# A change to a kernel

A Trainium2 kernel in raw Bass. Each change is traced through the code before it is run; then its result is given, and at the end why.

## The inputs

From the reference program:

~~~python
kernel_name = 'mk_decoder_preln_d4_seqx_r8_e8f1c8'
~~~

The reference program's inputs, by name, type and shape:

~~~text
x: float32 [4, 512, 128]
ctx_1024: float32 [4, 32, 128]
L0_attn_W_kv: float32 [128, 32]
L0_attn_g_kv: float32 [32]
L0_attn_W_kdec: float32 [32, 128]
L0_attn_W_vdec: float32 [32, 128]
L0_attn_W_q: float32 [128, 64]
L0_attn_W_qdec: float32 [64, 128]
L0_attn_W_krope: float32 [128, 512]
L0_attn_W_qrope: float32 [64, 512]
L0_attn_W_o: float32 [128, 128]
L0_xattn_Wq: float32 [128, 128]
L0_xattn_bq: float32 [128]
L0_xattn_Wk: float32 [128, 128]
L0_xattn_bk: float32 [128]
L0_xattn_Wv: float32 [128, 128]
L0_xattn_bv: float32 [128]
L0_xattn_Wo: float32 [128, 128]
L0_xattn_bo: float32 [128]
L0_ffn_rms_weight: float32 [128]
L0_ffn_gate_w: float32 [8, 128]
L0_ffn_w1: float32 [8, 448, 128]
L0_ffn_w2: float32 [8, 128, 448]
L0_ffn_w3: float32 [8, 448, 128]
L1_attn_Wq: float32 [128, 128]
L1_attn_Wk: float32 [128, 128]
L1_attn_Wv: float32 [128, 128]
L1_attn_Wo: float32 [128, 128]
L1_xattn_Wq: float32 [128, 128]
L1_xattn_bq: float32 [128]
L1_xattn_Wk: float32 [128, 128]
L1_xattn_bk: float32 [128]
L1_xattn_Wv: float32 [128, 128]
L1_xattn_bv: float32 [128]
L1_xattn_Wo: float32 [128, 128]
L1_xattn_bo: float32 [128]
L1_ffn_gate_w: float32 [128, 64]
L1_ffn_shared_gate_w: float32 [128, 1]
L1_ffn_shared_gate_up_w: float32 [128, 512]
L1_ffn_shared_down_w: float32 [256, 128]
L1_ffn_expert_gate_up_w: float32 [64, 128, 128]
L1_ffn_expert_down_w: float32 [64, 64, 128]
L2_attn_w_q: float32 [128, 128]
L2_attn_w_k: float32 [128, 128]
L2_attn_w_v: float32 [128, 128]
L2_attn_w_o: float32 [128, 128]
L2_attn_rel_emb: float32 [65, 8]
L2_ffn_gate_w: float32 [128, 8]
L2_ffn_gate_b: float32 [8]
L2_ffn_w1: float32 [8, 128, 512]
L2_ffn_b1: float32 [8, 512]
L2_ffn_w2: float32 [8, 512, 128]
L2_ffn_b2: float32 [8, 128]
L2_ffn_ws1: float32 [128, 512]
L2_ffn_bs1: float32 [512]
L2_ffn_ws2: float32 [512, 128]
L2_ffn_bs2: float32 [128]
L3_attn_wq: float32 [128, 64]
L3_attn_wk: float32 [128, 64]
L3_attn_wv: float32 [128, 64]
L3_attn_fcq_w: float32 [64, 1024]
L3_attn_fcq_b: float32 [1024]
L3_attn_fck_w: float32 [64, 1024]
L3_attn_fck_b: float32 [1024]
L3_attn_fcv_w: float32 [64, 1024]
L3_attn_fcv_b: float32 [1024]
L3_attn_fco_w: float32 [1024, 128]
L3_attn_fco_b: float32 [128]
L3_xattn_Wq: float32 [128, 128]
L3_xattn_bq: float32 [128]
L3_xattn_Wk: float32 [128, 128]
L3_xattn_bk: float32 [128]
L3_xattn_Wv: float32 [128, 128]
L3_xattn_bv: float32 [128]
L3_xattn_Wo: float32 [128, 128]
L3_xattn_bo: float32 [128]
L3_ffn_router_w: float32 [16, 128]
L3_ffn_bias: float32 [16]
L3_ffn_gate_w: float32 [16, 128, 128]
L3_ffn_up_w: float32 [16, 128, 128]
L3_ffn_down_w: float32 [16, 128, 128]
L3_ffn_sh_gate_w: float32 [128, 256]
L3_ffn_sh_up_w: float32 [128, 256]
L3_ffn_sh_down_w: float32 [256, 128]
~~~

## The kernel

This version passes the check below. Parts that the changes do not touch are left out, as marked.

~~~python
import numpy as np
import concourse.bass as bass
from concourse import mybir
from contextlib import ExitStack
F32 = mybir.dt.float32
BF16 = mybir.dt.bfloat16
F32R = mybir.dt.float32r
ALU = mybir.AluOpType
ACT = mybir.ActivationFunctionType
AX = mybir.AxisListType
B, S, D, H, M = 4, 512, 128, 16, 32
T = B * S
NC = 4
NEG = -1.0e30
class Pack:
    def __init__(self):
        self.at, self.n = {}, 0
# ... lines 18 to 90 left out
        for part in range(2):
# ... lines 92 to 155 left out
    E = a["L2_attn_rel_emb"]
# ... lines 157 to 165 left out
    b1 = np.concatenate([a["L2_ffn_b1"].reshape(32, 128), a["L2_ffn_bs1"].reshape(4, 128)], 0).T
# ... lines 167 to 199 left out
    up = np.concatenate([a["L2_ffn_w1"].transpose(1, 0, 2).reshape(128, 32, 128), a["L2_ffn_ws1"].reshape(128, 4, 128)], 1)
# ... lines 201 to 216 left out
    def __init__(self, sem, step=1):
        self.sem, self.step, self.n, self.at = sem, step, 0, {}
    def up(self, key):
        self.n += self.step
        assert self.at.get(key, self.n) == self.n, key
        self.at[key] = self.n
        return self.sem, self.step
# ... lines 224 to 235 left out
    def then_inc(self, sem, n):
        return self
class Eng:
    def __init__(self, e):
        self.e, self.seen = e, {}
    def wait_ge(self, sem, v):
        if self.e is not None and self.seen.get(sem.name, 0) < v:
            self.e.wait_ge(sem, v)
            self.seen[sem.name] = v
    def matmul(self, o, l, r, start=True, stop=True):
        return self.e.matmul(o, l, r, start=start, stop=stop) if self.e else Unwritten()
    def transpose(self, o, i, identity):
        n = i.shape[0]
        return self.e.transpose(o, i, identity[0:n, 0:n]) if self.e else Unwritten()
    def activation(self, o, i, f, bias=0.0, scale=1.0, accum=None):
        if not self.e:
            return Unwritten()
        if accum is None:
            return self.e.activation(o, i, f, bias=bias, scale=scale)
        return self.e.activation(o, i, f, bias=bias, scale=scale, accum_out=accum)
    def tt(self, o, a, b, op):
        return self.e.tensor_tensor(o, a, b, op) if self.e else Unwritten()
# ... lines 258 to 265 left out
    def copy(self, o, i):
        return self.e.tensor_copy(o, i) if self.e else Unwritten()
    def reduce(self, o, i, op, neg=False):
        return self.e.tensor_reduce(o, i, AX.X, op, negate=neg) if self.e else Unwritten()
# ... lines 270 to 283 left out
    def memset(self, o, v):
        return self.e.memset(o, v) if self.e else Unwritten()
    def max8(self, o, i):
        return self.e.max(o, i) if self.e else Unwritten()
    def match_replace(self, o, to_replace, values, imm):
        if not self.e:
            return Unwritten()
        return self.e.match_replace(out=o, in_to_replace=to_replace, in_values=values, imm_value=imm)
    def dma_start(self, o, i):
        return self.e.dma_start(o, i) if self.e else Unwritten()
# ... lines 294 to 296 left out
    def __init__(self, items):
        self.items, self.taken, self.of, self.before = items, [], {}, {}
    def take(self, key):
        n = len(self.taken)
        self.of[key] = self.items[n % len(self.items)]
        self.before[key] = self.taken[n - len(self.items)] if n >= len(self.items) else None
# ... lines 303 to 307 left out
    def __init__(self, items):
        super().__init__(items)
        self.last, self.out, self.turn, self.at = [None] * len(items), [False] * len(items), 0, {}
# ... lines 311 to 316 left out
        self.of[key], self.before[key], self.last[i], self.out[i] = self.items[i], self.last[i], key, True
# ... lines 318 to 322 left out
        for what, i in order:
# ... lines 324 to 327 left out
def view(ap, *dims):
    return bass.AP(ap.tensor, ap.offset, [list(ap.ap[0])] + [list(x) for x in dims])
def R(ap):
    return ap.bitcast(F32R)
def ch(c):
    return slice(c * 512, (c + 1) * 512)
def tile(c):
    return slice(c * 128, (c + 1) * 128)
class Stage:
    def __init__(self, tag):
        self.tag = tag
    def pe(self, e):
        pass
    def act(self, e):
        pass
    def dve(self, e):
        pass
    def pool(self, e):
        pass
    def sp(self, e):
        pass
class Kit:
    def __init__(self, nc, ins, ctx):
        self.nc, self.ins, self.ctx = nc, ins, ctx
# ... lines 352 to 354 left out
        self.xT = self.sb("xT_sb", T)
        self.lnT = self.sb("lnT_sb", T)
# ... lines 357 to 360 left out
        self.fw = self.sb("fw_sb", self.FN)
# ... lines 362 to 368 left out
        self.banks = ctx.enter_context(nc.psum_tensor("ps", [128, 8 * 512], F32))
        self.ps = [self.banks[:, ch(i)] for i in range(8)]
        self.areas = 0
        self.summed = self.event("summed")
        self.exped = self.event("exped")
        self.made_a = self.event("made_a")
        self.maxed = self.event("maxed")
        self.made_v = self.event("made_v")
        self.made_g = self.event("made_g")
        self.ended = self.event("ended")
        self.weights = [self.event(f"w{i}", 16) for i in range(4)]
        self.ffn = [self.event(f"f{i}", 16) for i in range(4)]
    def event(self, name, step=1):
        s = self.signals[name] = Signal(self.ctx.enter_context(self.nc.semaphore("s_" + name)), step)
        return s
    def sb(self, name, cols, dt=F32, rows=128):
        return self.ctx.enter_context(self.nc.sbuf_tensor(name, [rows, cols], dt))
    def dram(self, name, shape, dt=F32):
        return self.nc.dram_tensor("scr_" + name, shape, dt).ap()
    def cst(self, name):
        at, r, c = self.C.at[name]
        return self.wc[0:r, at:at + c]
    def wt(self, l, name, a=0, b=None):
        at, r, c = self.L[l].at[name]
        return self.wr[l % 2][0:r, at + a:at + (c if b is None else b)]
# ... lines 394 to 396 left out
        self.parts, self.np, self.nr = None, 0, parts
# ... lines 398 to 410 left out
    def skip(self, n):
        self.seg[0][1] = n
    def get(self, cols, rows=128):
# ... lines 414 to 418 left out
    def ring(self, n, cols, rows=128):
        return Slots([self.get(cols, rows) for _ in range(n)])
    def parting(self, n, cols):
        return Slots([self.part(cols) for _ in range(n)])
class Norm(Stage):
    def __init__(self, k, tag):
        super().__init__(tag)
        self.k = k
        A = Area(k)
        self.xc, self.sq, self.r = A.get(T), A.get(T), A.get(16)
    def pe(self, e):
        k, t = self.k, self.tag
        for c in range(NC):
            e.matmul(k.ps[c][:, :], k.cst("mean"), k.xT[:, ch(c)]).then_inc(*k.summed.up((t, "mean", c)))
        self.roots_pe(e)
    def roots_pe(self, e):
        k, t, sq = self.k, self.tag, self.sq
# ... lines 436 to 442 left out
                ins = e.matmul(k.ps[c][:, tile(i)], sq[:, tile(4 * c + i)], k.cst("id"))
# ... lines 444 to 472 left out
    def __init__(self, k, tag, hT, sq, r):
        Stage.__init__(self, tag)
        self.k, self.hT, self.sq, self.r = k, hT, sq, r
    def pe(self, e):
        self.roots_pe(e)
    def act(self, e):
        k, t = self.k, self.tag
        for c in range(NC):
            e.activation(self.sq[:, ch(c)], k.lnT[:, ch(c)], ACT.Square).then_inc(*k.made_a.up((t, "square", c)))
        self.roots_act(e, "eps6")
# ... lines 483 to 493 left out
        A = Area(k)
        self.kT, self.c4, self.Kb, self.Vb = A.get(128), A.get(512), A.get(2048), A.get(2048)
        self.Q, self.P, self.PT = A.ring(2, 512), A.ring(6, 512), A.ring(3, 512)
        self.O, self.st = A.ring(2, 512), A.ring(6, 64)
        ps = k.ps
        self.Sb, self.Tb, self.Ob, self.Mb = Slots([ps[0], ps[1]]), Slots([ps[2], ps[3]]), Slots([ps[4], ps[5]]), Slots([ps[6], ps[7]])
# ... lines 500 to 502 left out
        self.order = [("query", 0)]
# ... lines 504 to 545 left out
        for what, i in self.order:
# ... lines 547 to 559 left out
                    ins = e.transpose(self.Tb[i][:, tile(c)], self.P[i][:, tile(c)], k.cst("id"))
# ... lines 561 to 580 left out
        for what, i in self.order:
# ... lines 582 to 607 left out
        for what, i in self.order:
# ... lines 609 to 633 left out
        for what, i in self.order:
# ... lines 635 to 643 left out
        A = Area(k)
# ... lines 645 to 649 left out
        self.Mb = [k.ps[6], k.ps[7]]
# ... lines 651 to 654 left out
        Mb = self.Mb
# ... lines 656 to 664 left out
                ins = e.matmul(X[:, tile(a)], k.cst("ones")[0:1, :], k.wt(1, "xbv"), start=False)
# ... lines 666 to 768 left out
    def __init__(self, k, tag):
        super().__init__(tag)
        self.k = k
        A = Area(k)
        self.a = [A.get(512, rows=32) for _ in range(2)]
# ... lines 774 to 780 left out
            e.matmul(k.ps[2 + b % 2][:, :], k.ctxF[:, tile(b)], self.a[b % 2]).then_inc(*k.summed.up((t, "output", b)))
# ... lines 782 to 787 left out
    def dve(self, e):
        k, t = self.k, self.tag
        for b in range(B):
            e.wait_ge(*k.summed[t, "output", b])
            e.tt(k.xT[:, ch(b)], k.xT[:, ch(b)], k.ps[2 + b % 2][:, :], ALU.add).then_inc(*k.made_v.up((t, "output", b)))
# ... lines 793 to 800 left out
    def sp(self, e):
        for raw, (name, _) in zip(self.raw, self.tabs):
            e.dma_start(raw, self.k.ins[name]).then_inc(*self.picks.up("all" if name == self.tabs[-1][0] else name))
# ... lines 804 to 809 left out
    def __init__(self, k, tag, l, nJ, nR, by_query, causal, lag):
        super().__init__(tag)
        self.k, self.l, self.nJ, self.nR, self.by_query, self.causal, self.lag = k, l, nJ, nR, by_query, causal, lag
        self.order = []
        self.obias, self.rel = None, None
    def buffers(self, A):
        ps = self.k.ps
        self.Sb, self.Tb, self.Ob, self.Mb = Slots(ps[0:3]), Slots(ps[3:5]), Slots(ps[5:6]), Banks(ps[6:8])
# ... lines 818 to 820 left out
    shared = {"wide": "scaled", "output": "added"}
# ... lines 822 to 828 left out
        order, nJ, nR = self.order, self.nJ, self.nR
        LAG, PVLAG = self.lag
        batches = [(b, r, cb) for b in range(B) for r in range(nR) for cb in range(4)]
        bg, pend, pvq, n = [], [], [], [0]
        def step():
            for x in list(bg):
                if next(x, bg) is bg:
                    bg.remove(x)
# ... lines 837 to 909 left out
        k, t, W = self.k, self.tag, 128 // self.nJ
        self.begin_pe(e)
        for what, i in self.order:
# ... lines 913 to 924 left out
                    ins = e.transpose(self.Tb[i][:, tile(kt)], self.P[i][:, tile(kt)], k.cst("id"))
# ... lines 926 to 948 left out
                    ins = e.matmul(X[:, tile(c)], self.wide[:, tile(c)], k.cst("id"))
# ... lines 950 to 965 left out
        for what, i in self.order:
# ... lines 967 to 995 left out
        ins = e.activation(o, i, ACT.Copy) if made is k.made_a else e.copy(o, i)
# ... lines 997 to 1000 left out
        turns, W = 0, 128 // self.nJ
        before = None
        for what, i in self.order:
# ... lines 1004 to 1041 left out
        for what, i in self.order:
# ... lines 1043 to 1050 left out
        self.shared = self.shared | {"turn": "turn read", "sine": "sine read", "value": "value", "stack": "stack read", "near": "near",
                                     "weights": "weights", "near values": "near values", "near output": "near output"}
        A = Area(k, (k.fw, 0, k.FN), (k.wr[1], 2560, k.WR[1]), parts=11264)
# ... lines 1054 to 1130 left out
        if what in ("turn", "sine", "value", "stack", "near", "weights", "near values", "near output"):
            self.free(e, name)
            X = self.Mb[name]
        if what in ("turn", "sine"):
# ... lines 1135 to 1139 left out
                ins = e.matmul(X[:, tile(c)], k.cst("ones")[0:1, :], k.wt(2, "e0r"), start=False)
# ... lines 1141 to 1146 left out
        elif what in ("near", "weights", "near values", "near output"):
# ... lines 1148 to 1167 left out
        X = self.Mb["stack", i][:, :]
        ins = e.activation(o, X, ACT.Copy) if made is k.made_a else e.copy(o, X)
# ... lines 1170 to 1205 left out
        elif what in ("near", "weights", "near output"):
# ... lines 1207 to 1234 left out
        for what, i in self.order:
# ... lines 1236 to 1252 left out
        self.R, self.PS = A.get(512), A.ring(2, 512)
# ... lines 1254 to 1260 left out
        for what in ("weights", "near values", "near output"):
# ... lines 1262 to 1269 left out
        lo = 32 if qt == 0 else 0
# ... lines 1271 to 1317 left out
                ins = e.transpose(X[:, tile(c)], self.PS[i][:, tile(c)], k.cst("id"))
# ... lines 1319 to 1411 left out
class Turned(Stage):
# ... lines 1413 to 1595 left out
    def both_pe(self, e, u, v):
# ... lines 1597 to 1613 left out
        for n in range(max(len(terms) for _, terms, _, _, _ in work)):
            for X, terms, mask, key, old in work:
                if n < len(terms):
                    if n == 0 and old is not None:
                        e.wait_ge(*k.exped[old])
                    last = n == len(terms) - 1 and not self.causal
# ... lines 1620 to 1627 left out
    def fill_pe(self, e, u, X):
        k, (count, every) = self.k, self.fill
        if (u[2] * self.nP + u[3]) % every == 0:
            for _ in range(count):
                e.matmul(X[:, 0:512], k.idb[:, :], view(k.cmb[:, :], [0, 4], [1, 128]))
# ... lines 1633 to 1685 left out
    def dve(self, e):
# ... lines 1687 to 1689 left out
        for what, i in self.order:
            if what == "both":
# ... lines 1692 to 1695 left out
                M = self.M[b, g]
# ... lines 1697 to 1703 left out
            elif what == "low maxima":
                M, n = self.M[i], 8 * self.nP
                hi, lo = view(M[:, at:], [self.pitch, n]), view(M[:, at + 1:], [self.pitch, n])
# ... lines 1707 to 1751 left out
class Eights(Turned):
    shared = Turned.shared | {"maxima": "maxima"}
# ... lines 1754 to 1791 left out
    def stack_pe(self, e, i, parts):
# ... lines 1793 to 1796 left out
        for n, a in enumerate("qk"):
            hi, lo = parts[a]
# ... lines 1799 to 1822 left out
class Attention1(Eights):
    shared = Eights.shared | {"value": "value"}
# ... lines 1825 to 1899 left out
    def prepare_pool(self, e, what, i):
        k, t = self.k, self.tag
        if what == "rope":
            b, a = i
            o, hi, lo = self.f[i], self.HL[b, a, "hi"], self.HL[b, a, "lo"]
# ... lines 1905 to 1911 left out
class Attention0(Eights):
    shared = Eights.shared | {"kv": "kv", "norm": "norm", "query": "query", "content": "content", "value": "value"}
# ... lines 1914 to 2077 left out
    def prepare_pool(self, e, what, i):
        k, t = self.k, self.tag
        if what == "content":
            b, a = i
            hi, lo = self.CL[b, a, "hi"], self.CL[b, a, "lo"]
# ... lines 2083 to 2087 left out
        elif what == "rope":
            b, g, a = i
            o, hi, lo = self.f[i], self.HL[b, g, a, "hi"], self.HL[b, g, a, "lo"]
# ... lines 2091 to 2099 left out
class Attention3(Turned):
    shared = {"turned": "scaled", "output": "added", "narrow": "narrow", "bias": "bias", "maxima": "maxima", "queries": "queries",
# ... lines 2102 to 2279 left out
    def prepare_dve(self, e, what, i):
# ... lines 2281 to 2287 left out
        elif what in ("queries", "keys"):
            X, hi, lo = self.Mb[what, i], self.parts[what[0] + "h"], self.parts[what[0] + "l"]
# ... lines 2290 to 2312 left out
class Sparse(Stage):
    N = 32
    def __init__(self, k):
# ... lines 2316 to 2322 left out
        A, A1 = Area(k, parts=5 * T + 3 * 256), Area(k)
# ... lines 2324 to 2343 left out
    def bank(self, a):
        return self.k.ps[4 + a][:, 0:128]
    def weights(self, p, i):
        return self.k.fw[:, p * 384 + i * 128:p * 384 + i * 128 + 128]
# ... lines 2348 to 2406 left out
    def up_pe(self, e, p):
# ... lines 2408 to 2413 left out
    def down_pe(self, e, p):
        k, t = self.k, self.tag
        e.wait_ge(*k.made_v[t, "hidden", p])
        e.wait_ge(*k.made_v[t, "output parts", p - 1])
        e.matmul(self.bank(3), self.F[p % 3], self.weights(p, 2)).then_inc(*k.summed.up((t, "down", p)))
# ... lines 2419 to 2511 left out
    def begin_pool(self, e):
# ... lines 2513 to 2519 left out
        for i in range(8):
# ... lines 2521 to 2523 left out
            if i > 3:
                e.wait_ge(*k.summed[t, "shared down", i // 2 - 2])
            e.tt(f, self.SS[i % 2], self.SU[i % 2], ALU.mult).then_inc(*k.made_g.up((t, "half product", i)))
            e.wait_ge(*k.made_g[t, "half product", i])
            e.wait_ge(*k.made_g[t, "shared gate", NC - 1])
            e.tt(f, f, self.gate[:, ch(i // 2)], ALU.mult).then_inc(*k.made_g.up((t, "product", i)))
    def pool(self, e):
        k, t = self.k, self.tag
        self.begin_pool(e)
        for n in self.steps():
            if self.due(n - 2):
# ... lines 2535 to 2538 left out
                e.tt(self.ww[p % 4], g[:, 128 + 2 * p:130 + 2 * p], k.cst("either"), ALU.mult).then_inc(*k.made_g.up((t, "half weight", p)))
                e.wait_ge(*k.made_g[t, "half weight", p])
                e.tt(w, self.ww[p % 4][:, 0:1], self.ww[p % 4][:, 1:2], ALU.add).then_inc(*k.made_g.up((t, "weight", p)))
            if self.due(n):
                for name in ("none", "table", "weights"):
                    e.wait_ge(*self.stored[name])
# ... lines 2545 to 2547 left out
                e.gather(self.G[n % 4], self.tab, self.at[n % 4]).then_inc(*self.fetched[n % 4].up(n))
    def sp(self, e):
# ... lines 2550 to 2552 left out
        e.dma_start(self.code, bass.AP(code.tensor, 0, [[0, 128], [1, T]])).then_inc(*self.coded.up("in"))
        e.wait_ge(*k.made_g[t, "no token"])
        e.dma_start(self.tab[0:1, :], self.none).then_inc(*self.stored.up("none"))
        e.wait_ge(*k.made_a[t, "tokens", NC - 1])
        e.dma_start(rows(0, 128), view(r.rows, [192, 16], [1, 128])).then_inc(*self.stored.up("table"))
        e.wait_ge(*k.made_v[r.tag, "weights"])
        e.dma_start(rows(128, 64), view(r.rows[:, 128:], [192, 16], [1, 64])).then_inc(*self.stored.up("weights"))
        e.wait_ge(*k.made_a[t, "rows", NC - 1])
        e.dma_start(self.pos[:, :], self.places).then_inc(*self.stored.up("places"))
        e.wait_ge(*self.stored["places"])
        for p in range(self.N):
            if p > 1:
                e.wait_ge(*k.made_v[t, "matched", p - 2, 1])
            for h in range(2):
                e.dma_start(self.B[p % 2][64 * h:64 * h + 64, :], bass.AP(self.pos.tensor, (2 * p + h) * T, [[0, 64], [1, T]])
# ... lines 2568 to 2573 stand in the diff
        self.k, self.l, self.x, self.E, self.wT = k, l, x, E, wT
        self.Mb = [k.ps[6], k.ps[7]]
        self.steps = 0
        self.lg, self.w, self.sel = A1.get(16 * E), A1.get(16 * E), A1.get(16 * E)
        self.st = A1.get(32 + 128)
        self.gate = None
        self.bias = None
    def v3(self, s):
        return view(s, [self.E, 16], [1, self.E])
    def b3(self, s):
        return view(s, [1, 16], [0, self.E])
    def step(self, e, ins, key=None):
        k = self.k
        self.steps += 1
# ... lines 2588 to 2626 stand in the diff
        e.activation(self.w, self.w, ACT.Exp).then_inc(*k.exped.up((t, "w")))
    def act(self, e):
        self.exp_act(e)
    def shift_dve(self, e):
        self.step(e, e.reduce(self.st[:, 0:16], self.v3(self.lg), ALU.max))
        self.step(e, e.tt(self.v3(self.w), self.v3(self.lg), self.b3(self.st[:, 0:16]), ALU.subtract), (self.tag, "shifted"))
    def rank_dve(self, e, o, v, E, kk, t1, t2):
# ... lines 2634 to 2641 left out
    def norm_dve(self, e, key=None):
        st = self.st
        self.step(e, e.tt(self.w, self.w, self.sel, ALU.mult))
        self.step(e, e.reduce(st[:, 16:32], self.v3(self.w), ALU.add))
        self.step(e, e.reciprocal(st[:, 16:32], st[:, 16:32]))
        self.step(e, e.tt(self.v3(self.w), self.v3(self.w), self.b3(st[:, 16:32]), ALU.mult), key)
    def store_sp(self, e, scr, sem, rows):
        k, t = self.k, self.tag
# ... lines 2650 to 2671 stand in the diff
    def __init__(self, k, A1, rows):
        super().__init__(k, "route1", 1, A1, k.lnT, 64, None)
        self.er, self.rows = A1.get(1024), rows
        self.mbf = A1.get(512).bitcast(BF16)
    def logits_pe(self, e):
        k, t, E = self.k, self.tag, self.E
        for n in range(2):
            for i in range(8):
                ins = e.matmul(self.Mb[n][:, i * E:i * E + E], k.lnT[:, tile(8 * n + i)], k.wt(1, "gate"))
            ins.then_inc(*k.summed.up((t, "logits", n)))
# ... lines 2682 to 2691 left out
    def rows_pe(self, e, c, bank):
        k, t, E = self.k, self.tag, self.E
        e.wait_ge(*k.made_v[t, "taken", 1])
# ... lines 2695 to 2697 left out
    def choose_dve(self, e):
        k, t, st, E = self.k, self.tag, self.st, 64
# ... lines 2700 to 2717 left out
    def dve(self, e):
        k, t, E = self.k, self.tag, self.E
        self.steps = 0
        for n in range(2):
            e.wait_ge(*k.summed[t, "logits", n])
            self.step(e, e.copy(self.lg[:, ch(n)], self.Mb[n][:, :]), (t, "logits", n))
        self.choose_dve(e)
class Each:
    def __init__(self, k, tag, names):
        self.of = {n: k.event(f"{tag}_{n}", 16) for n in names}
    def up(self, name):
        return self.of[name].up(name)
# ... lines 2730 to 2739 stand in the diff
        e.activation(self.lg, self.lg, ACT.Sigmoid).then_inc(*k.exped.up((t, "w")))
    def choose_dve(self, e):
        k, t = self.k, self.tag
        s, gs, gq, pm = self.s, self.gs, self.gq, self.pm
        e.wait_ge(*k.exped[t, "w"])
        self.step(e, e.tt(self.v3(s), self.v3(self.lg), view(k.wt(3, "bias"), [0, 16], [1, 16]), ALU.add))
        col = lambda i: view(s[:, i:i + 1], [4, 64])
        first = True
        for i in range(4):
            for j in range(i + 1, 4):
                self.step(e, e.tt(gs if first else pm, col(i), col(j), ALU.add))
                if not first:
                    self.step(e, e.tt(gs, gs, pm, ALU.max))
                first = False
        self.rank_dve(e, gq, gs, 4, 2, self.t1, self.t2)
        v4 = lambda a: view(a, [4, 64], [1, 4])
# ... lines 2756 to 2763 stand in the diff
        self.step(e, e.reciprocal(st[:, 16:32], st[:, 0:16]))
# ... lines 2765 to 2963 stand in the diff
        self.k = k
    def dve(self, e):
        k = self.k
        for o, i in ((k.cmb, k.cm[:, :]), (k.idb, k.cst("id")), (k.trib, k.cst("tri")), (k.oneb, k.cst("ones"))):
            e.copy(o[:, :], i)
def build(nc, ins, out, dbg=None):
    ctx = ExitStack()
    k = Kit(nc, ins, ctx)
    stored = k.event("stored", 16)
# ... lines 2973 to 2981 left out
    def load_w(e, l):
        e.dma_start(k.wr[l % 2][:, 0:k.L[l].n], ins[f"w{l}"]).then_inc(*k.weights[l].up("in"))
    def load_f(e, l):
        e.dma_start(k.fw[:, 0:ins[f"f{l}"].shape[1]], ins[f"f{l}"]).then_inc(*k.ffn[l].up("in"))
# ... lines 2986 to 2988 left out
    def through(e, run):
        e.wait_ge(*start["all"])
        done = 0
        for i, part in enumerate(parts):
            e.wait_ge(*k.weights[i // 3]["in"])
# ... lines 2994 to 2998 left out
            if dbg is not None:
                all_ended(e, done)
                e.wait_ge(*stored["dbg", i])
    def pe(e):
        through(e, lambda s, e: s.pe(e))
    def act(e):
        through(e, lambda s, e: s.act(e))
    def dve(e):
        through(e, lambda s, e: s.dve(e))
    def pool(e):
        through(e, lambda s, e: s.pool(e))
    def sp(e):
# ... lines 3011 to 3067 left out
~~~

## The check

Each version is built for the chip and then run in the instruction-level simulator with its race detector on. The run must end, and the outputs must be finite and agree with the reference within bounds. A version can fail by a data race, a semaphore race, a deadlock, NaN or inf, wrong values, a read of memory that it has not written, or a refusal by the build. The simulator fills memory that was never written with NaN and refuses most reads of bytes that still belong to an earlier tile.

## Change 1, to the kernel above

~~~diff
--- before.py
+++ after.py
@@ -2568,6 +2568,7 @@
                             ).then_inc(*self.spread[p % 2].up(p if h else (p, 0)))
         e.wait_ge(*k.made_v[t, "matched", self.N - 1, 1])
         e.dma_start(self.inverse, bass.AP(code.tensor, T, [[0, 128], [1, T]])).then_inc(*self.coded.up("inverse"))
+BIG = 3e38
 class Routing(Stage):
     def __init__(self, k, tag, l, A1, x, E, wT):
         super().__init__(tag)
@@ -2588,39 +2589,17 @@
         key = key or (self.tag, "chain", self.steps)
         ins.then_inc(*k.made_v.up(key))
         e.wait_ge(*k.made_v[key])
-    def pe(self, e):
-        k, t, E = self.k, self.tag, self.E
-        gate = k.wt(self.l, "gate")
-        per = 512 // E
-        for n, i0 in enumerate(range(0, 16, per)):
-            for i in range(i0, min(i0 + per, 16)):
-                r = self.Mb[n % 2][:, (i - i0) * E:(i - i0) * E + E]
-                ins = e.matmul(r, self.x[:, tile(i)], gate, stop=self.bias is None)
-                if self.bias is not None:
-                    ins = e.matmul(r, k.cst("ones")[0:1, :], self.bias, start=False)
-            ins.then_inc(*k.summed.up((t, "logits", n)))
-        self.middle_pe(e)
-        e.wait_ge(*k.made_v[t, "weights"])
-        for c in range(NC):
-            e.wait_ge(*k.made_v[t, "rows", c - 2])
-            for i in range(4):
-                ins = e.transpose(self.Mb[c % 2][0:E, tile(i)], self.w[:, (4 * c + i) * E:(4 * c + i) * E + E], k.cst("id"))
-            ins.then_inc(*k.summed.up((t, "rows", c)))
-    def middle_pe(self, e):
-        pass
-    def dve(self, e):
+    def logits_dve(self, e):
         k, t, E = self.k, self.tag, self.E
         self.steps = 0
-        per = 512 // E
-        for n, i0 in enumerate(range(0, 16, per)):
-            m = min(per, 16 - i0)
-            e.wait_ge(*k.summed[t, "logits", n])
-            self.step(e, e.copy(self.lg[:, i0 * E:(i0 + m) * E], self.Mb[n % 2][:, 0:m * E]),
-                      (t, "logits" if i0 + m == 16 else "some logits"))
+        e.wait_ge(*k.summed[t, "logits", 0])
+        self.step(e, e.copy(self.lg, self.Mb[1][:, 0:16 * E]), (t, "logits"))
         self.choose_dve(e)
+    def rows_dve(self, e):
+        k, t, E = self.k, self.tag, self.E
         for c in range(NC):
             e.wait_ge(*k.summed[t, "rows", c])
-            e.copy(self.wT[0:E, ch(c)], self.Mb[c % 2][0:E, :]).then_inc(*k.made_v.up((t, "rows", c)))
+            e.copy(self.wT[0:E, ch(c)], self.Mb[1][0:E, :]).then_inc(*k.made_v.up((t, "rows", c)))
     def exp_act(self, e):
         k, t = self.k, self.tag
         e.wait_ge(*k.made_v[t, "shifted"])
@@ -2650,22 +2629,24 @@
         e.wait_ge(*k.made_v[t, "rows", NC - 1])
         e.dma_start(scr[0:rows, :], self.wT[0:rows, :]).then_inc(*sem.up("rows"))
 class Routing0(Routing):
-    def __init__(self, k, A1, x, wT):
-        super().__init__(k, "route0", 0, A1, x, 8, wT)
-        self.t1, self.t2 = A1.get(1024), A1.get(1024)
+    def __init__(self, k, A, x):
+        super().__init__(k, "route0", 0, A, x, 8, A.get(T, 8))
+        self.W = A.ring(2, T)
+        self.t1, self.t2 = self.W.items[0][:, 0:1024], self.W.items[0][:, 1024:2048]
     def choose_dve(self, e):
         self.shift_dve(e)
         e.wait_ge(*self.k.exped[self.tag, "w"])
         self.rank_dve(e, self.sel, self.w, 8, 2, self.t1, self.t2)
         self.norm_dve(e, (self.tag, "weights"))
 class Routing2(Routing):
-    def __init__(self, k, A1, x, wT):
-        super().__init__(k, "route2", 2, A1, x, 8, wT)
-        self.t1, self.t2 = A1.get(1024), A1.get(1024)
+    def __init__(self, k, A, x):
+        super().__init__(k, "route2", 2, A, x, 8, A.get(T, 8))
+        self.W = A.ring(2, T)
+        self.t1, self.t2 = A.get(1024), A.get(1024)
         self.bias = k.wt(2, "gateb")
     def choose_dve(self, e):
+        self.shift_dve(e)
         self.rank_dve(e, self.sel, self.lg, 8, 2, self.t1, self.t2)
-        self.shift_dve(e)
         e.wait_ge(*self.k.exped[self.tag, "w"])
         self.norm_dve(e, (self.tag, "weights"))
 class Routing1(Routing):
@@ -2730,10 +2711,11 @@
     def __getitem__(self, name):
         return self.of[name][name]
 class Routing3(Routing):
-    def __init__(self, k, A1, x, wT):
-        super().__init__(k, "route3", 3, A1, x, 16, wT)
-        self.s, self.gs, self.gq, self.pm = A1.get(256), A1.get(64), A1.get(64), A1.get(64)
-        self.t1, self.t2 = A1.get(4096), A1.get(4096)
+    def __init__(self, k, A, x):
+        super().__init__(k, "route3", 3, A, x, 16, A.get(T, 16))
+        self.W = A.ring(2, T)
+        self.s, self.gs, self.gq, self.pm = A.get(256), A.get(64), A.get(64), A.get(64)
+        self.t1, self.t2 = A.get(256), A.get(256)
     def act(self, e):
         k, t = self.k, self.tag
         e.wait_ge(*k.made_v[t, "logits"])
@@ -2756,8 +2738,13 @@
         self.step(e, e.tt(v4(s), v4(s), view(gq, [1, 64], [0, 4]), ALU.mult))
         self.step(e, e.ts(pm, gq, -1.0, ALU.add))
         self.step(e, e.tt(v4(s), v4(s), view(pm, [1, 64], [0, 4]), ALU.add))
-        self.rank_dve(e, self.sel, s, 16, 4, self.t1, self.t2)
         st = self.st
+        for i in range(16):
+            self.step(e, e.max8(st[:, 32 + 8 * i:40 + 8 * i], s[:, 16 * i:16 * i + 16]))
+        self.step(e, e.memset(view(st[:, 36:], [8, 16], [1, 4]), BIG))
+        for i in range(16):
+            self.step(e, e.match_replace(self.t1[:, 16 * i:16 * i + 16], st[:, 32 + 8 * i:40 + 8 * i], s[:, 16 * i:16 * i + 16], BIG))
+        self.step(e, e.tt(self.sel, self.t1, s, ALU.not_equal))
         self.step(e, e.tt(self.w, self.lg, self.sel, ALU.mult))
         self.step(e, e.reduce(st[:, 0:16], self.v3(self.w), ALU.add))
         self.step(e, e.ts(st[:, 0:16], st[:, 0:16], 1e-20, ALU.add))
@@ -2765,199 +2752,267 @@
         self.step(e, e.tt(self.v3(self.w), self.v3(self.w), self.b3(st[:, 16:32]), ALU.mult))
         self.step(e, e.ts(self.w, self.w, 2.5, ALU.mult), (t, "weights"))
 class Experts(Stage):
-    def __init__(self, k, l, A, x, units, scr, stored, fn, gated, bias=None):
+    def __init__(self, k, l, A, route, x, hidden, units, shared, ahead, rows_at, fn, gated, bias=None):
         super().__init__(f"experts{l}")
-        self.k, self.l, self.x, self.units, self.scr, self.stored = k, l, x, units, scr, stored
-        self.fn, self.gated, self.bias = fn, gated, bias
+        self.k, self.l, self.x, self.route, self.units, self.fn, self.gated, self.bias = k, l, x, route, units, fn, gated, bias
+        self.wT = route.wT
         self.w = 3 if gated else 2
-        self.W = A.ring(2, T)
+        self.W = route.W
         self.spread = [k.event(f"spread{l}_{i}", 16) for i in range(2)]
-        self.S, self.F = A.ring(4, 512), A.ring(3, 512)
-        self.H, self.A = A.parting(3, 768), A.parting(4, 1024)
-        self.G = Slots([k.ps[i] for i in ([4, 5] if gated else [4, 5, 6, 7])])
-        self.U = Slots([k.ps[6], k.ps[7]])
+        self.stored = k.event(f"stored{l}", 16)
+        self.scr = k.dram(f"w{l}", [16, T])
+        self.S, self.F = A.ring(4 if gated else 6, 512), A.ring(hidden, 512) if gated else None
+        self.H = A.parting(3, 256 * (self.w - 1))
+        self.G = Slots([k.ps[i] for i in ([4, 5] if gated else [4, 5, 6])])
+        self.U0, self.U = Slots([k.ps[6]]), Slots([k.ps[6], k.ps[7]])
         self.xh, self.xl = A.part(T), A.part(T)
-        self.order = [("part", 0, 0)]
-        n, late, pend = len(units), [], []
-        for u in range(n):
+        fill = [(u, c) for u in list(shared) + list(range(ahead)) for c in range(NC)]
+        main = [(u, c) for u in range(ahead, len(units)) if u not in shared for c in range(NC)]
+        self.shared, self.ahead, self.filled, self.main = list(shared), ahead, fill, main
+        self.last = fill[-1]
+        self.group, groups = {}, []
+        for u in range(len(units)):
+            if units[u] is not None:
+                if not groups or groups[-1] != units[u]:
+                    groups.append(units[u])
+                    self.W.take(len(groups) - 1)
+                self.group[u] = len(groups) - 1
+        self.groups = groups
+        n = sorted({u for u, c in main})
+        self.order = [("part", u, 0) for u in n[:2]] + [("logits", 0, 0)]
+        for u in n:
             self.H.take(u)
-            if units[u][0] is not None:
-                self.W.take(u)
-            for c in range(NC):
-                if c == 1 and u + 1 < n:
-                    self.order.append(("part", u + 1, 0))
-                self.order.append(("up", u, c))
-                for ring in (self.G, self.S, self.U, self.F, self.A):
-                    ring.take((u, c))
-                late.append((u, c))
-                if len(late) > 1:
-                    self.order.append(("parts", *late[0]))
-                    pend.append(late.pop(0))
+        pend = []
+        for i, uc in enumerate(fill):
+            if i == rows_at:
+                self.order.append(("rows", 0, 0))
+            self.order.append(("fill", *uc))
+            if uc[0] in self.shared:
+                pend.append(uc)
                 if len(pend) > 2:
                     self.order.append(("down", *pend.pop(0)))
-        self.order += [("parts", *x) for x in late] + [("down", *x) for x in pend + late]
-    def three(self, e, o, u, i, hi, lo, start, stop):
-        h = self.H[u]
-        wh, wl = R(h[:, i * 128:i * 128 + 128]), R(h[:, 384 + i * 128:384 + i * 128 + 128])
-        e.matmul(o, wh, R(hi), start=start, stop=False)
-        e.matmul(o, wh, R(lo), start=False, stop=False)
-        return e.matmul(o, wl, R(hi), start=False, stop=stop)
+        self.order += [("down", *uc) for uc in pend]
+        if rows_at >= len(fill):
+            self.order.append(("rows", 0, 0))
+        first, pend = [uc for uc in fill if uc[0] not in self.shared], []
+        self.first = list(first)
+        for i, (u, c) in enumerate(main):
+            if c == 1 and n.index(u) + 2 < len(n):
+                self.order.append(("part", n[n.index(u) + 2], 0))
+            if first:
+                self.order.append(("weigh", *first[0]))
+                pend.append(first.pop(0))
+            self.order.append(("up", u, c))
+            pend.append((u, c))
+            m = 2
+            while len(pend) > 2 and m:
+                self.order.append(("down", *pend.pop(0)))
+                m -= 1
+        self.order += [("down", *uc) for uc in pend]
+        self.downs = [(u, c) for what, u, c in self.order if what == "down"]
+        self.last_of = {self.group[u]: (u, c) for what, u, c in self.order if what == "weigh" or what == "up"}
+        for what, u, c in self.order:
+            if what in ("fill", "up"):
+                self.G.take((u, c))
+                self.S.take((u, c))
+                if gated:
+                    (self.U0 if what == "fill" else self.U).take((u, c))
+                    self.F.take((u, c))
+    def weights(self, u, i):
+        return self.k.fw[:, (u * self.w + i) * 128:(u * self.w + i) * 128 + 128]
+    def three(self, e, o, u, i, c):
+        h, n = self.H[u], 128 * (self.w - 1)
+        wh, wl = R(h[:, i * 128:i * 128 + 128]), R(h[:, n + i * 128:n + i * 128 + 128])
+        hi, lo = R(self.xh[:, ch(c)]), R(self.xl[:, ch(c)])
+        e.matmul(o, wh, hi, start=True, stop=False)
+        e.matmul(o, wh, lo, start=False, stop=False)
+        return e.matmul(o, wl, hi, start=False, stop=True)
+    def logits_pe(self, e):
+        k, r = self.k, self.route
+        bank, E = r.Mb[1], r.E
+        if r.bias is not None:
+            e.matmul(bank[:, 0:16 * E], k.cst("ones")[0:1, :], view(r.bias, [0, 16], [1, E]), stop=False)
+        for i in range(16):
+            ins = e.matmul(bank[:, i * E:i * E + E], self.x[:, tile(i)], k.wt(self.l, "gate"), start=r.bias is None,
+                           stop=r.bias is None or i == 15)
+        ins.then_inc(*k.summed.up((r.tag, "logits", 0)))
+    def rows_pe(self, e):
+        k, r = self.k, self.route
+        E = r.E
+        e.wait_ge(*k.made_v[r.tag, "weights"])
+        for c in range(NC):
+            e.wait_ge(*k.made_v[r.tag, "rows", c - 1])
+            for i in range(4):
+                ins = e.transpose(r.Mb[1][0:E, tile(i)], r.w[:, (4 * c + i) * E:(4 * c + i) * E + E], k.cst("id"))
+            ins.then_inc(*k.summed.up((r.tag, "rows", c)))
+    def fill_pe(self, e, u, c):
+        k, t = self.k, self.tag
+        uc = (u, c)
+        e.wait_ge(*k.ffn[self.l]["in"])
+        e.wait_ge(*k.made_a[t, "hidden", self.G.before[uc]])
+        e.matmul(self.G[uc][:, :], self.weights(u, 0), self.x[:, ch(c)]).then_inc(*k.summed.up((t, "gate", u, c)))
+        if self.gated:
+            e.wait_ge(*k.made_a[t, "copied", self.U0.before[uc]])
+            e.matmul(self.U0[uc][:, :], self.weights(u, 1), self.x[:, ch(c)]).then_inc(*k.summed.up((t, "up", u, c)))
+    def up_pe(self, e, u, c):
+        k, t = self.k, self.tag
+        uc = (u, c)
+        e.wait_ge(*k.made_v[t, "part", u])
+        e.wait_ge(*k.made_a[t, "hidden", self.G.before[uc]])
+        self.three(e, self.G[uc][:, :], u, 0, c).then_inc(*k.summed.up((t, "gate", u, c)))
+        if self.gated:
+            if self.U.before[uc] is not None:
+                e.wait_ge(*k.made_v[t, "product", self.U.before[uc]])
+            else:
+                e.wait_ge(*k.made_a[t, "copied", self.last])
+                e.wait_ge(*k.made_v[self.route.tag, "rows", NC - 1])
+            self.three(e, self.U[uc][:, :], u, 1, c).then_inc(*k.summed.up((t, "up", u, c)))
+    def down_pe(self, e, u, c):
+        k, t = self.k, self.tag
+        uc = (u, c)
+        if not self.gated:
+            e.wait_ge(*(k.made_a[t, "hidden", uc] if u in self.shared else k.made_g[t, "weighed", uc]))
+        elif u in self.shared:
+            e.wait_ge(*k.made_g[t, "product", uc])
+        elif uc in self.filled:
+            e.wait_ge(*k.made_g[t, "weighed", uc])
+        else:
+            e.wait_ge(*k.made_v[t, "product", uc])
+        first, last = u == self.downs[0][0], u == self.downs[-1][0]
+        e.matmul(k.ps[c][:, :], self.weights(u, self.w - 1), (self.F if self.gated else self.S)[uc], start=first, stop=last
+                 ).then_inc(*k.summed.up((t, "down", u, c)))
     def pe(self, e):
-        k, t, n = self.k, self.tag, len(self.units)
+        k = self.k
         for what, u, c in self.order:
-            uc = (u, c)
-            if what == "up":
-                e.wait_ge(*k.made_v[t, "part", u])
-                e.wait_ge(*k.made_a[t, "hidden", self.G.before[uc]])
-                self.three(e, self.G[uc][:, :], u, 0, self.xh[:, ch(c)], self.xl[:, ch(c)], True, True
-                           ).then_inc(*k.summed.up((t, "gate", u, c)))
+            if what == "logits":
+                self.logits_pe(e)
+            elif what == "rows":
+                self.rows_pe(e)
+            elif what == "fill":
+                self.fill_pe(e, u, c)
+            elif what == "up":
+                if self.l == 2 and (u, c) == self.main[0]:
+                    for i in range(NC):
+                        e.wait_ge(*k.made_v["route2", "rows", i])
+                        e.matmul(k.ps[i][:, :], k.wt(2, "b2"), self.wT[0:8, ch(i)], start=False, stop=False)
+                self.up_pe(e, u, c)
+            elif what == "down":
+                self.down_pe(e, u, c)
+    def hidden_act(self, e, u, c):
+        k, t = self.k, self.tag
+        uc, p = (u, c), self.S.before[u, c]
+        e.wait_ge(*k.summed[t, "gate", u, c])
+        if not self.gated and p is not None:
+            e.wait_ge(*k.summed[(t, "down") + p])
+        elif p in self.filled:
+            e.wait_ge(*k.made_g[t, "product", p])
+        elif p is not None:
+            e.wait_ge(*k.made_v[t, "product", p])
+        b = 0.0 if self.bias is None else k.wt(self.l, self.bias, u, u + 1)
+        e.activation(self.S[uc], self.G[uc][:, :], self.fn, bias=b).then_inc(*k.made_a.up((t, "hidden", uc)))
+    def copied_act(self, e, u, c):
+        k, t = self.k, self.tag
+        uc = (u, c)
+        e.wait_ge(*k.summed[t, "up", u, c])
+        if self.F.before[uc] is not None:
+            e.wait_ge(*k.summed[(t, "down") + self.F.before[uc]])
+        e.activation(self.F[uc], self.U0[uc][:, :], ACT.Copy).then_inc(*k.made_a.up((t, "copied", uc)))
+    def act(self, e):
+        k, t = self.k, self.tag
+        for c in range(NC):
+            e.activation(R(self.xh[:, ch(c)]), self.x[:, ch(c)], ACT.Copy).then_inc(*k.made_a.up((t, "upper", c)))
+        m = 128 * (self.w - 1)
+        for what, u, c in self.order:
+            if what == "part":
+                e.wait_ge(*k.ffn[self.l]["in"])
+                if self.H.before[u] is not None:
+                    e.wait_ge(*k.summed[t, "up" if self.gated else "gate", self.H.before[u], NC - 1])
+                e.activation(R(self.H[u][:, 0:m]), k.fw[:, u * self.w * 128:u * self.w * 128 + m], ACT.Copy
+                             ).then_inc(*k.made_a.up((t, "part", u)))
+            elif what == "logits":
+                self.route.act(e)
+            elif what == "fill":
+                self.hidden_act(e, u, c)
                 if self.gated:
-                    e.wait_ge(*k.made_v[t, "product", self.U.before[uc]])
-                    self.three(e, self.U[uc][:, :], u, 1, self.xh[:, ch(c)], self.xl[:, ch(c)], True, True
-                               ).then_inc(*k.summed.up((t, "up", u, c)))
-            elif what == "down":
-                a = self.A[uc]
-                e.wait_ge(*k.made_v[t, "parts", uc])
-                self.three(e, k.ps[c][:, :], u, self.w - 1, a[:, 0:512], a[:, 512:1024], u == 0, u == n - 1 and self.l != 2
-                           ).then_inc(*k.summed.up((t, "down", u, c)))
-        if self.l == 2:
-            for c in range(NC):
-                e.wait_ge(*k.made_v["route2", "rows", c])
-                e.matmul(k.ps[c][:, :], k.wt(2, "b2"), self.wT[0:8, ch(c)], start=False).then_inc(*k.summed.up((t, "end", c)))
-    def act(self, e):
-        k, t = self.k, self.tag
+                    self.copied_act(e, u, c)
+            elif what == "up":
+                self.hidden_act(e, u, c)
+    def dve(self, e):
+        k, t = self.k, self.tag
+        m = 128 * (self.w - 1)
+        for c in range(NC):
+            e.wait_ge(*k.made_a[t, "upper", c])
+            e.tt(R(self.xl[:, ch(c)]), self.x[:, ch(c)], self.xh[:, ch(c)], ALU.subtract).then_inc(*k.made_v.up((t, "lower", c)))
         for what, u, c in self.order:
             uc = (u, c)
             if what == "part":
-                e.wait_ge(*k.ffn[self.l]["in"])
-                if self.H.before[u] is not None:
-                    e.wait_ge(*k.summed[t, "down", self.H.before[u], NC - 1])
-                m = self.w * 128
-                e.activation(R(self.H[u][:, 0:m]), k.fw[:, u * m:u * m + m], ACT.Copy).then_inc(*k.made_a.up((t, "part", u)))
-            elif what == "up":
-                e.wait_ge(*k.summed[t, "gate", u, c])
-                if self.gated:
-                    e.wait_ge(*k.made_v[t, "product", self.S.before[uc]])
-                else:
-                    e.wait_ge(*k.made_v[t, "parts", self.S.before[uc]])
-                b = 0.0 if self.bias is None else k.wt(self.l, self.bias, u, u + 1)
-                e.activation(self.S[uc], self.G[uc][:, :], self.fn, bias=b).then_inc(*k.made_a.up((t, "hidden", uc)))
-            elif what == "parts":
-                f = (self.F if self.gated else self.S)[uc]
-                if self.gated:
-                    e.wait_ge(*k.made_v[t, "product", uc])
-                elif self.units[u][0] is not None:
-                    e.wait_ge(*k.made_g[t, "weighed", uc])
-                else:
-                    e.wait_ge(*k.made_a[t, "hidden", uc])
-                if self.A.before[uc] is not None:
-                    e.wait_ge(*k.summed[(t, "down") + self.A.before[uc]])
-                e.activation(R(self.A[uc][:, 0:512]), f, ACT.Copy).then_inc(*k.made_a.up((t, "parts", uc)))
-    def dve(self, e):
-        k, t = self.k, self.tag
-        for what, u, c in self.order:
-            uc = (u, c)
-            if what == "part":
-                m = self.w * 128
                 e.wait_ge(*k.made_a[t, "part", u])
-                e.tt(R(self.H[u][:, 384:384 + m]), k.fw[:, u * m:u * m + m], self.H[u][:, 0:m], ALU.subtract
+                e.tt(R(self.H[u][:, m:2 * m]), k.fw[:, u * self.w * 128:u * self.w * 128 + m], self.H[u][:, 0:m], ALU.subtract
                      ).then_inc(*k.made_v.up((t, "part", u)))
+            elif what == "logits":
+                self.route.logits_dve(e)
+            elif what == "rows":
+                self.route.rows_dve(e)
             elif what == "up" and self.gated:
-                if self.units[u][0] is not None:
-                    e.wait_ge(*k.made_g[t, "weighed", uc])
-                else:
-                    e.wait_ge(*k.made_a[t, "hidden", uc])
+                e.wait_ge(*k.made_g[t, "weighed", uc])
                 e.wait_ge(*k.summed[t, "up", u, c])
-                e.wait_ge(*k.made_v[t, "parts", self.F.before[uc]])
+                if self.F.before[uc] is not None:
+                    e.wait_ge(*k.summed[(t, "down") + self.F.before[uc]])
                 e.tt(self.F[uc], self.S[uc], self.U[uc][:, :], ALU.mult).then_inc(*k.made_v.up((t, "product", uc)))
-            elif what == "parts":
-                f = (self.F if self.gated else self.S)[uc]
-                e.wait_ge(*k.made_a[t, "parts", uc])
-                e.tt(R(self.A[uc][:, 512:1024]), f, self.A[uc][:, 0:512], ALU.subtract).then_inc(*k.made_v.up((t, "parts", uc)))
-        n = len(self.units)
         for c in range(NC):
             x = k.xT[:, ch(c)]
+            e.wait_ge(*k.summed[t, "down", self.downs[-1][0], c])
             if self.l == 2:
-                e.wait_ge(*k.summed[t, "end", c])
                 e.stt(x, k.ps[c][:, :], k.wt(2, "bs2"), x, ALU.add, ALU.add).then_inc(*k.made_v.up((t, "output", c)))
-                continue
-            e.wait_ge(*k.summed[t, "down", n - 1, c])
-            e.tt(x, x, k.ps[c][:, :], ALU.add).then_inc(*k.made_v.up((t, "output", c)))
-            if self.l == 0:
-                e.wait_ge(*k.made_v[t, "output", c])
-                e.tt(x, x, k.lnT[:, ch(c)], ALU.add).then_inc(*k.made_v.up((t, "sum", c)))
+            else:
+                if self.l == 0:
+                    e.wait_ge(*k.made_g[t, "sum", c])
+                e.tt(x, x, k.ps[c][:, :], ALU.add).then_inc(*k.made_v.up((t, "output", c)))
     def pool(self, e):
         k, t = self.k, self.tag
+        for uc in self.filled if self.gated else ():
+            e.wait_ge(*k.made_a[t, "copied", uc])
+            e.tt(self.F[uc], self.F[uc], self.S[uc], ALU.mult).then_inc(*k.made_g.up((t, "product", uc)))
+        if self.l == 0:
+            for c in range(NC):
+                x = k.xT[:, ch(c)]
+                e.tt(x, x, k.lnT[:, ch(c)], ALU.add).then_inc(*k.made_g.up((t, "sum", c)))
         for what, u, c in self.order:
-            if what == "up" and self.units[u][0] is not None:
-                e.wait_ge(*k.made_a[t, "hidden", (u, c)])
-                e.wait_ge(*self.spread[self.W.taken.index(u) % 2][u])
-                s = self.S[u, c]
-                e.tt(s, s, self.W[u][:, ch(c)], ALU.mult).then_inc(*k.made_g.up((t, "weighed", (u, c))))
+            if what in ("weigh", "up"):
+                g = self.group[u]
+                s = (self.F if what == "weigh" else self.S)[u, c]
+                e.wait_ge(*(k.made_g[t, "product", (u, c)] if what == "weigh" else k.made_a[t, "hidden", (u, c)]))
+                e.wait_ge(*self.spread[g % 2][g])
+                e.tt(s, s, self.W[g][:, ch(c)], ALU.mult).then_inc(*k.made_g.up((t, "weighed", (u, c))))
     def sp(self, e):
         k, t = self.k, self.tag
+        self.route.store_sp(e, self.scr, self.stored, self.route.E)
         e.wait_ge(*self.stored["rows"])
-        for n, u in enumerate(self.W.taken):
-            rows = self.units[u][0]
-            if self.W.before[u] is not None:
-                e.wait_ge(*k.made_g[t, "weighed", (self.W.before[u], NC - 1)])
+        for g, rows in enumerate(self.groups):
+            if self.W.before[g] is not None:
+                e.wait_ge(*k.made_g[t, "weighed", self.last_of[self.W.before[g]]])
             c = 128 // len(rows)
             for i, r in enumerate(rows):
-                e.dma_start(self.W[u][i * c:i * c + c, :], bass.AP(self.scr.tensor, r * T, [[0, c], [1, T]])
-                            ).then_inc(*self.spread[n % 2].up(u if i == len(rows) - 1 else (u, i)))
-class Parts(Stage):
-    def __init__(self, k, X):
-        super().__init__("parts" + X.tag)
-        self.k, self.X = k, X
-    def act(self, e):
-        X = self.X
-        for c in range(NC):
-            e.activation(R(X.xh[:, ch(c)]), X.x[:, ch(c)], ACT.Copy).then_inc(*self.k.made_a.up((self.tag, c)))
-    def dve(self, e):
-        X = self.X
-        for c in range(NC):
-            e.wait_ge(*self.k.made_a[self.tag, c])
-            e.tt(R(X.xl[:, ch(c)]), X.x[:, ch(c)], X.xh[:, ch(c)], ALU.subtract)
-class Store(Stage):
-    def __init__(self, k, routing, scr, stored):
-        super().__init__(routing.tag + "s")
-        self.k, self.routing, self.scr, self.stored = k, routing, scr, stored
-    def act(self, e):
-        e.wait_ge(*self.stored["rows"])
-    def sp(self, e):
-        k, r = self.k, self.routing
-        r.store_sp(e, self.scr, self.stored, r.E)
+                e.dma_start(self.W[g][i * c:i * c + c, :], bass.AP(self.scr.tensor, r * T, [[0, c], [1, T]])
+                            ).then_inc(*self.spread[g % 2].up(g if i == len(rows) - 1 else (g, i)))
 def ffn_stages(k, l):
-    EPARTS = 2 * T + 3 * 768 + 4 * 1024
     before = [Norm(k, f"norm_ffn{l}")]
     if l == 1:
         return before + [Sparse(k)]
-    A, A1 = Area(k, parts=EPARTS), Area(k, parts=0 if l == 3 else EPARTS)
-    stored = k.event(f"stored{l}", 16)
-    scr = k.dram(f"w{l}", [16, T])
+    A = Area(k, parts=2 * T + 3 * (256 if l == 2 else 512))
     if l == 0:
-        hT, sq, wT = A1.get(T), A1.get(T), A1.get(T, 8)
-        before.append(RootMean(k, "root_mean", hT, sq, A1.get(16)))
-        r = Routing0(k, A1, hT, wT)
+        hT = A.get(T)
+        r = Routing0(k, A, hT)
+        before.append(RootMean(k, "root_mean", hT, r.W.items[1], A.get(16)))
         units = []
         for p in range(4):
-            units += [([2 * p], 0)] * 3 + [([2 * p, 2 * p + 1], 0)] + [([2 * p + 1], 0)] * 3
-        X = Experts(k, 0, A, hT, units, scr, stored, ACT.Silu, True)
-    elif l == 2:
-        wT = A.get(T, 8)
-        A1.skip(T)
-        r = Routing2(k, A1, k.lnT, wT)
-        units = [([u // 4], 0) for u in range(32)] + [(None, 0)] * 4
-        X = Experts(k, 2, A, k.lnT, units, scr, stored, ACT.Gelu, False, "b1")
-        X.wT = wT
-    else:
-        wT = A1.get(T, 16)
-        r = Routing3(k, A1, k.lnT, wT)
-        units = [([e], 0) for e in range(16)] + [(None, 0)] * 2
-        X = Experts(k, 3, A, k.lnT, units, scr, stored, ACT.Silu, True)
-    if l == 3:
-        return before + [r, Store(k, r, scr, stored), Parts(k, X), X]
-    return before + [Parts(k, X), r, Store(k, r, scr, stored), X]
+            units += [[2 * p]] * 3 + [[2 * p, 2 * p + 1]] + [[2 * p + 1]] * 3
+        return before + [Experts(k, 0, A, r, hT, 10, units, [], 2, 8, ACT.Silu, True)]
+    if l == 2:
+        units = [[u // 4] for u in range(32)] + [None] * 4
+        return before + [Experts(k, 2, A, Routing2(k, A, k.lnT), k.lnT, 0, units, range(32, 36), 0, 10, ACT.Gelu, False, "b1")]
+    units = [[e] for e in range(16)] + [None] * 2
+    return before + [Experts(k, 3, A, Routing3(k, A, k.lnT), k.lnT, 7, units, range(16, 18), 1, 12, ACT.Silu, True)]
 class Shared(Stage):
     def __init__(self, k):
         super().__init__("shared")
~~~

### Trace

1. Hunks in order.
 - `BIG = 3e38` becomes a module constant.
 - `Routing.pe`, `middle_pe` and `dve` go. `logits_dve` and `rows_dve` arrive, both on `Mb[1]` (`ps[7]`).
 - Routing0, 2 and 3 take `A`, and own `wT` and the ring `W`. Routing0's `t1`, `t2` lie in `W.items[0]`. Routing2 shifts before ranking.
 - Routing3 selects with `max8`, `memset`, `match_replace` and `not_equal`; its `t1`, `t2` shrink to 256.
 - Experts is rescheduled: fills (plain fp32, `ps[4..6]`), logits, rows, weighs, ups, and downs into `ps[0..3]`; new `F` depths, group indices and `U0`. Parts and Store are removed.
 - `ffn_stages` changes its areas and arguments.

2. Do the stage inputs still have producers? The removed Routing `pe` read `self.x[:, tile(i)]` and wrote `Mb` with no wait inside the stage, so stage entry ordered those in the passing version. The lines that do it (2994 to 2998) are left out. New first reads of `x` and first uses of `ps[4..7]` rest on the same entry. `xh` is written with `(t, "upper", c)`, and DVE waits on it before writing `xl`. The "part" increments come later on the same DVE counter, so PE's wait on `made_v[t, "part", u]` covers both `xl` and `xh`.

3. Logits bank. In layer 2 one bias matmul starts columns 0 to 127 of `ps[7]`; sixteen matmuls of 8 columns then use `start=False`. Every column has its bit set, so each adds. In layers 0 and 3 each matmul starts alone and nothing accumulates later; the Trainium skill's PSUM page says a start clears bits, not data. DVE waits on `(r.tag, "logits", 0)`, which the sixteenth increments, and MATMULs complete in order. The layer 2 stop falls only on i=15; that page gives `last_mm` no effect.

4. Router chain deadlock? ACT runs upper, two parts, then `route.act`, before any fill. DVE runs lower, two parts, then the whole router chain. PE issues logits first, so all three meet. In Routing2 the shift produces `w`, ACT's Exp works on `w`, and rank reads `lg`. `norm_dve` follows the wait on `exped`. No cycle.

5. Routing3's selection. `st` has 160 columns; the last max8 writes 32+120 to 159, so it fits. The memset covers offsets 36 to 39, 44 to 47, up to 156 to 159: ranks 5 to 8 of each token. `match_replace` writes `t1` for 16 slices of 16, filling 256. The top four become 3e38, finite in fp32; the BIG targets match nothing, since scores are ordinary numbers and masked ones are -1. `not_equal` then yields 1 at exactly four places. `rank_dve` on 4 groups needs 16*4*4 = 256 columns, which the new `t1`, `t2` hold. Every call goes through `step`, which waits for itself.

6. Rows. PE waits `weights`, then `rows, c - 1` before each reuse of the single bank. For c=0 the key is -1; the old code used -2 and -1 in the same place, and the lookup itself is left out. DVE copies after `summed rows c`. In layers 0 and 3, `ps[7]` is next taken by `U`; a first use waits on `rows, NC - 1` and on `copied, self.last` for `ps[6]`. Layer 2's `G` stops at `ps[6]`, so nothing else touches `ps[7]`.

7. Layer 3 fills: 8 shared then 4 ahead, with F depth 7. Fill i (shared, i at least 2) is followed by down i-2. Fill 7's copy waits for down of fill 0, issued after fill 2; fill 11's waits for fill 4, issued after fill 6. Shared downs wait on Pool's product, which needs only the copied and hidden values. Main: m0 (F index 12) waits down of fill 5; m3 (15) waits down of ahead f0, issued at i=1; m6 (18) waits f3, issued at i=4; m7 (19) waits m0, issued at i=1. Every awaited down precedes its consumer in PE order.

8. Layer 0 fills: 8 ahead, F depth 10. m0 and m1 are fresh; m2 waits f0, whose down is issued at i=1; m9 waits f7, down at i=8. Pool order weigh then up matches. S depth 4: a hidden write waits `made_g product` for a filled predecessor, otherwise `made_v product`. That is the last reader in either case.

9. W recycling. In layer 0 group 0 is units 0, 1, 2, with weighs running to i=7 (1,3). `last_of` is built over `order`, so later entries win and group 0 gives (1,3), not (2,3). Group 2 first appears at i=8 (unit 4), so its DMA into slot 0 waits correctly and Pool is not blocked earlier. Two-row group 1 increments its semaphore by 32 and the wait takes the final value. The next DMA on that semaphore is issued only after the group's weighing, so no partial count is shared.

10. W aliases: `t1`, `t2` in slot 0 and RootMean's `sq` in slot 1. SP fills W only after `stored["rows"]`, which needs DVE rows, PE transposes and `weights`; rank has finished by then, and PE's reads of `sq` were issued earlier on an in-order engine. Closed by that wait.

11. Accumulation in `ps[0..3]`. Layer 0: start for unit 0; the downs run (0,0), (2,0), (0,1), (2,1), so each bank starts before its first add. Layer 2: start on unit 32, all shared downs precede main, `b2` adds at the first up after its rows waits, and stop is on unit 31. Layer 3 starts on 16 and ends on 15. DVE waits for the last unit per c, and the one matmul without an increment completes before it.

12. H ring of 3: part u+2 is issued at c==1 of u and overwrites u-1, waiting on its `up` (gated) or `gate` at c=3, already issued. Parts sum: 2T plus 3*512, or 3*256 for layer 2, equal to the `parting` and `part` calls. Area totals cannot be formed, its capacity being left out. Layer 2's S depth 6 waits for downs six back.

13. Residual, layer 0: Pool adds `lnT` to `xT`; experts read `hT`, so nobody else touches `xT` there, and DVE waits `made_g sum c`. Operands on Pool are all SBUF; ACT and DVE read PSUM with one PSUM input each.

14. Weighing: no fault stands in printed lines. The riskiest new access is PE and DVE reusing F and `ps[6]`/`ps[7]` across the fill-to-main switch, closed by `e.wait_ge(*k.made_a[t, "copied", self.last])`, the rows wait and the down waits. Residual doubt lies in unseen Area capacity and stage entry. The forecast is a pass.

Verdict before the run: it passes the check (chance of passing: 82 in 100).

### Result

The version passed the check. It also gave the right result on a Trainium2 chip.

## Why change 1 passed

A near version failed with a data race:

~~~text
RaceCondition: Single-core race (core 0)
WRITE(work13) without proper synchronization with prior op READ(work13) which is Pool instruction #171, but this WRITE is only synchronized with Pool instructions through #170. The current op is SDMA packets on HWDGE queue of SP (qSPDynamicHW) engines 0,1,2,3,4,5,6,7,8,9,10,11,12,13,14,15 (#13 on engine 0).
Prior Instruction I-25728 :  PL TensorTensor wait:S[s_made_g]>=150 out=[dt.float32@work13_set+12848:[[16128, 128], [1, 512]]] in=[dt.float32@work13_set+12848:[[16128, 128], [1, 512]], dt.float32@work13_set+4640:[[16128, 128], [1, 512]]] op=AluOpType.mult  update:S[s_made_g]++1
[cut]
~~~

From that version to this one:

~~~diff
--- before.py
+++ after.py
@@ -2779,5 +2779,4 @@
                 self.group[u] = len(groups) - 1
         self.groups = groups
-        self.last_of = {g: max(u for u in self.group if self.group[u] == g) for g in range(len(groups))}
         n = sorted({u for u, c in main})
         self.order = [("part", u, 0) for u in n[:2]] + [("logits", 0, 0)]
@@ -2812,4 +2811,5 @@
         self.order += [("down", *uc) for uc in pend]
         self.downs = [(u, c) for what, u, c in self.order if what == "down"]
+        self.last_of = {self.group[u]: (u, c) for what, u, c in self.order if what == "weigh" or what == "up"}
         for what, u, c in self.order:
             if what in ("fill", "up"):
@@ -2834,5 +2834,6 @@
             e.matmul(bank[:, 0:16 * E], k.cst("ones")[0:1, :], view(r.bias, [0, 16], [1, E]), stop=False)
         for i in range(16):
-            ins = e.matmul(bank[:, i * E:i * E + E], self.x[:, tile(i)], k.wt(self.l, "gate"), start=r.bias is None)
+            ins = e.matmul(bank[:, i * E:i * E + E], self.x[:, tile(i)], k.wt(self.l, "gate"), start=r.bias is None,
+                           stop=r.bias is None or i == 15)
         ins.then_inc(*k.summed.up((r.tag, "logits", 0)))
     def rows_pe(self, e):
@@ -2990,5 +2991,5 @@
         for g, rows in enumerate(self.groups):
             if self.W.before[g] is not None:
-                e.wait_ge(*k.made_g[t, "weighed", (self.last_of[self.W.before[g]], NC - 1)])
+                e.wait_ge(*k.made_g[t, "weighed", self.last_of[self.W.before[g]]])
             c = 128 // len(rows)
             for i, r in enumerate(rows):
~~~

The easiest break was reuse of the two slots of `W` in layer 0. Group 0 holds units 0, 1 and 2. Units 0 and 1 are filled ahead and weighed late; unit 2 goes through "up". Pool's order is `weigh (0,0)`, `up (2,0)`, up to `weigh (0,3)`, `up (2,3)`, then `weigh (1,0)` to `weigh (1,3)`, interleaved with unit 3. The highest unit is therefore not the last reader.

The near version took `max(u ...)`, so SP's refill of slot 0 for group 2 waited for `(2, 3)`. The message fits: the write is ordered only through Pool #170, likely `(2,3)`, while #171 still reads. #171 waits on `s_made_g`, as only a "weigh" does, and it reads 512 columns at 4640. That is 2048 + 2048 + 3*128 + 160, the start of `W` if the area begins at zero and hands out columns in code order. So #171 is likely `weigh (1,0)`.

This version builds `last_of` over `self.order`, where later entries overwrite earlier ones, and waits `self.last_of[self.W.before[g]]`, here `(1, 3)`. The rule, from code and message: a refill must wait for the slot's last reader in issue order. The changed `stop=` has no part in that race.

The trace in hindsight. Step 9 decided it: "group 0 gives (1,3), not (2,3)" names exactly the pair the near version got wrong, and its trips (weighs to i=7, unit 4 at i=8) recount correctly. Step 14 ranked another access riskiest, the fill-to-main switch of `F` and the banks.

Step 11 is false in "the one matmul without an increment": `for i in range(NC)` issues four `b2` matmuls, none with an increment. Its conclusion survives, since MATMULs complete in order.

Steps 2, 5, 6 and 12 leaned on left-out lines: stage entry, `rank_dve`, the lookup of key -1 and the area capacity. The pass settles those doubts for the simulator, and the right result on the chip agrees.

To carry over. When a reordered schedule lets early units of a group be consumed after later ones, derive the wait that guards refilling their shared slot from the consuming engine's issue order, not from the highest unit index.
